# A change to a kernel

A Trainium2 kernel in Tile for eight cores. Each change is traced through the code before it is run; then its result is given, and at the end why.

## The inputs

From the reference program:

~~~python
kernel_name = 'mk_prb_d1_jaxref_r8_2c0a81'
_drawn_inputs = setup_float32
def setup_float32(seed: int=0):
    np.random.seed(seed)
    _w = jnp.asarray
    def _L0_attn_setup():
        import jax, jax.numpy as jnp
        import numpy as np
        B, L, DIM = (4, 512, 128)
        H, DQK, DV, DINNER, CHUNK = (16, 64, 64, 64, 64)
        BASE_LR, BASE_WD = (0.001, 0.9)
        key = jax.random.key(0)
        ks = jax.random.split(key, 9)
        def s(k, shape, scale):
            return jax.random.normal(k, shape, jnp.float32) * scale
        return {'x': jax.random.normal(ks[0], (B, L, DIM), jnp.float32), 'Wq': s(ks[1], (H * DQK, DIM), DIM ** (-0.5)), 'Wk': s(ks[2], (H * DQK, DIM), DIM ** (-0.5)), 'Wv': s(ks[3], (H * DV, DIM), DIM ** (-0.5)), 'Wlr': s(ks[4], (2 * H, DIM), DIM ** (-0.5)), 'Wbeta': s(ks[5], (2 * H, DIM), DIM ** (-0.5)), 'Wo': s(ks[6], (DIM, H * DV), (H * DV) ** (-0.5)), 'W_in_init': s(ks[7], (1, DINNER, H, DQK), DQK ** (-0.5)), 'W_out_init': s(ks[8], (1, DINNER, H, DV), DINNER ** (-0.5))}
    _L0_attn_in = _L0_attn_setup()
    def _L0_ffn_setup():
        import jax, jax.numpy as jnp
        import numpy as np
        TOP_P = 0.8
        B, T, H, F, E = (2, 256, 128, 512, 8)
        key = jax.random.key(0)
        k0, k1, k2, k3 = jax.random.split(key, 4)
        x = jax.random.normal(k0, (B, T, H), jnp.float32)
        Wr = jax.random.normal(k1, (H, E), jnp.float32) * 0.02
        br = jnp.zeros((E,), jnp.float32)
        W1 = jax.random.normal(k2, (E, H, F), jnp.float32) * 0.02
        b1 = jnp.zeros((E, F), jnp.float32)
        W2 = jax.random.normal(k3, (E, F, H), jnp.float32) * 0.02
        b2 = jnp.zeros((E, H), jnp.float32)
        return {'x': x, 'Wr': Wr, 'br': br, 'W1': W1, 'b1': b1, 'W2': W2, 'b2': b2}
    _L0_ffn_in = _L0_ffn_setup()
    _d = {'L0_attn_x': _L0_attn_in['x'], 'L0_attn_Wq': _L0_attn_in['Wq'], 'L0_attn_Wk': _L0_attn_in['Wk'], 'L0_attn_Wv': _L0_attn_in['Wv'], 'L0_attn_Wlr': _L0_attn_in['Wlr'], 'L0_attn_Wbeta': _L0_attn_in['Wbeta'], 'L0_attn_Wo': _L0_attn_in['Wo'], 'L0_attn_W_in_init': _L0_attn_in['W_in_init'], 'L0_attn_W_out_init': _L0_attn_in['W_out_init'], 'L0_ffn_Wr': _L0_ffn_in['Wr'], 'L0_ffn_br': _L0_ffn_in['br'], 'L0_ffn_W1': _L0_ffn_in['W1'], 'L0_ffn_b1': _L0_ffn_in['b1'], 'L0_ffn_W2': _L0_ffn_in['W2'], 'L0_ffn_b2': _L0_ffn_in['b2']}
    _x0 = _d['L0_attn_x']
    _d['L0_attn_x'] = jax.random.normal(jax.random.fold_in(jax.random.key(0), 1), (8, 1024, 128), dtype=_x0.dtype)
    del _x0
    return _d
def setup_float32(seed=0):
    import zlib
    import numpy as np
    out = dict(_drawn_inputs(seed))
    spreads = {'L0_ffn_br': (0.0, 0.382), 'L0_ffn_b1': (0.0, 0.8), 'L0_ffn_b2': (0.0, 0.267)}
    factors = {'L0_attn_Wq': 8.0,
     'L0_attn_Wk': 8.0,
     'L0_attn_Wv': 8.0,
     'L0_attn_Wlr': 8.0,
     'L0_attn_Wbeta': 8.0,
     'L0_attn_Wo': 8.0,
     'L0_attn_W_in_init': 8.0,
     'L0_attn_W_out_init': 8.0,
     'L0_ffn_W1': 2.801,
     'L0_ffn_Wr': 2.851}
    for name, (base, spread) in spreads.items():
        noise = np.random.default_rng([zlib.crc32(name.encode()), seed]).standard_normal(out[name].shape)
        drawn = base * np.exp(spread * noise) if base else spread * noise
        out[name] = jnp.asarray(drawn.astype(out[name].dtype))
    for name, factor in factors.items():
        out[name] = (out[name] * factor).astype(out[name].dtype)
    return out
def setup_inputs():
    return {k: jnp.asarray(v).astype(jnp.bfloat16) for k, v in setup_float32(0).items()}
~~~

## The kernel

This version passes the check below.

~~~python
from concourse import mybir
import concourse.bass as bass
F32 = mybir.dt.float32
BF = mybir.dt.bfloat16
FH = mybir.dt.float16
ALU = mybir.AluOpType
ACT = mybir.ActivationFunctionType
AX = mybir.AxisListType
NT = 8
NCH = 16
NE = 8
def input_shard_spec():
    return {"L0_attn_x": (("core_a", "core_b", "hbm"), None, None)}
def kernel(tc, ins, outs):
    nc = tc.nc
    out = outs[0]
    V, S, G, T = nc.vector, nc.scalar, nc.gpsimd, nc.tensor
    x_d = ins["L0_attn_x"]
    def bc(ap, n):
        sh = list(ap.shape) + [n]
        return ap.unsqueeze(len(ap.shape)).to_broadcast(sh)
    from contextlib import ExitStack
    with ExitStack() as st:
        ep = st.enter_context
        cst = ep(tc.sbuf_pool(name="cst", bufs=1))
        wk = ep(tc.sbuf_pool(name="wk", bufs=2))
        wk3 = ep(tc.sbuf_pool(name="wk3", bufs=2))
        early = ExitStack()
        tmp = early.enter_context(tc.sbuf_pool(name="tmp", bufs=1))
        pz = ep(tc.psum_pool(name="pz", bufs=1))
        po = ep(tc.psum_pool(name="po", bufs=1))
        py = ep(tc.psum_pool(name="py", bufs=1))
        pf = ep(tc.psum_pool(name="pf", bufs=2))
        dr = ep(tc.tile_pool(name="dr", bufs=1, space=bass.MemoryType.DRAM))
        def grp(gi):
            return pz.tile([128, 2, 512], F32, name=f"fl{gi}", offset=gi * 4096)
        def side(gi, w):
            return pz.tile([128, 8, 64], F32, name=f"z{w}{gi}", offset=gi * 4096 + w * 2048)
        rr = [0]
        def any_pair():
            rr[0] += 1
            return grp(rr[0] % 2)
        def pfb(shape):
            return pf.tile(shape, F32, name="pf_t", tag="f")
        x_sb = cst.tile([128, NT, 128], BF, name="x_sb")
        for h in range(2):
            nc.sync.dma_start(out=x_sb[:, h * 4:(h + 1) * 4, :],
                              in_=x_d[0, h * 512:(h + 1) * 512].rearrange("(t p) d -> p t d", p=128))
        wT = {nm: cst.tile([128, 1024], BF, name=nm + "T") for nm in ("Wk", "Wq", "Wv")}
        def load_t(nm):
            nc.sync.dma_start_transpose(out=wT[nm][:], in_=ins["L0_attn_" + nm][:, :])
        wlb = cst.tile([64, 128], BF, name="wlb")
        nc.scalar.dma_start(out=wlb[0:32, :], in_=ins["L0_attn_Wlr"][:, :])
        nc.scalar.dma_start(out=wlb[32:64, :], in_=ins["L0_attn_Wbeta"][:, :])
        wrhs = cst.tile([128, 72], BF, name="wrhs")
        nc.scalar.dma_start(out=wrhs[:, 64:72], in_=ins["L0_ffn_Wr"][:, :])
        br_b = cst.tile([128, NE], BF, name="br_b")
        nc.scalar.dma_start(out=br_b[:], in_=ins["L0_ffn_br"][:].unsqueeze(0).to_broadcast([128, NE]))
        b1r = cst.tile([NE, 512], BF, name="b1r")
        nc.scalar.dma_start(out=b1r[:], in_=ins["L0_ffn_b1"][:, :])
        b2 = cst.tile([NE, 128], BF, name="b2")
        nc.scalar.dma_start(out=b2[:], in_=ins["L0_ffn_b2"][:, :])
        load_t("Wk")
        win0 = cst.tile([64, 1024], BF, name="win0")
        nc.sync.dma_start(out=win0[:], in_=ins["L0_attn_W_in_init"][0].rearrange("a h d -> a (h d)"))
        wout0 = cst.tile([64, 1024], BF, name="wout0")
        nc.sync.dma_start(out=wout0[:], in_=ins["L0_attn_W_out_init"][0].rearrange("a h d -> a (h d)"))
        load_t("Wv")
        load_t("Wq")
        w1 = tmp.tile([128, NE, 512], BF, name="w1")
        nc.sync.dma_start(out=w1[:], in_=ins["L0_ffn_W1"].rearrange("e h f -> h e f"))
        w2 = cst.tile([128, NE, 4, 128], BF, name="w2")
        nc.sync.dma_start(out=w2[:], in_=ins["L0_ffn_W2"].rearrange("e (p t) h -> p e t h", t=4))
        woT = cst.tile([128, 8, 128], BF, name="woT")
        nc.sync.dma_start_transpose(out=woT[:], in_=ins["L0_attn_Wo"][:, :])
        ET = mybir.EngineType
        ep(tc.manual_schedule(engines={ET.PE, ET.DVE, ET.Activation, ET.Pool}))
        def misc(shape):
            rr[0] += 1
            return py.tile(shape, F32, name="y_t", tag="y") if rr[0] % 2 else po.tile(shape, F32, name="o_t", tag="ob")
        ident = cst.tile([128, 128], BF, name="ident")
        idf = cst.tile([128, 128], F32, name="idf")
        V.memset(idf[:], 1.0)
        G.affine_select(out=idf[:], in_=idf[:], compare_op=ALU.is_equal, fill=0.0, base=0,
                        pattern=[[-1, 128]], channel_multiplier=1)
        nhalf = cst.tile([128, NT], F32, name="nhalf")
        G.memset(nhalf[:], -0.5)
        ones64 = cst.tile([128, 128], BF, name="ones64")
        V.memset(ones64[:], 1.0 / 64.0)
        nmean = cst.tile([128, 128], BF, name="nmean")
        V.memset(nmean[:], -1.0 / 128.0)
        sel = cst.tile([NE, NE, 128], BF, name="sel")
        V.memset(sel[:], 1.0 / 128.0)
        ltri = cst.tile([128, NE, NE], F32, name="ltri")
        V.memset(ltri[:], 1.0)
        V.tensor_copy(out=ident[:], in_=idf[:])
        id2 = cst.tile([128, 64], BF, name="id2")
        V.tensor_copy(out=id2[0:64, :], in_=idf[0:64, 0:64])
        V.tensor_copy(out=id2[64:128, :], in_=idf[64:128, 64:128])
        st6 = cst.tile([128, NT, 6], F32, name="st6")
        mv = cst.tile([128, NT, 2], F32, name="mv")
        rstd = cst.tile([128, NT], F32, name="rstd")
        veps = cst.tile([128, NT], F32, name="veps")
        xn = cst.tile([128, NT, 128], FH, name="xn")
        xnT = cst.tile([128, 1024], FH, name="xnT")
        def stats(h):
            hs = slice(h * 4, h * 4 + 4)
            for t in range(h * 4, h * 4 + 4):
                V.bn_stats(out=st6[:, t, :], in_=x_sb[:, t, :])
            for t in range(h * 4, h * 4 + 4):
                V.bn_aggr(out=mv[:, t, :], in_=st6[:, t, :])
            V.tensor_scalar(out=veps[:, hs], in0=mv[:, hs, 1], scalar1=1e-5, scalar2=None, op0=ALU.add)
            G.tensor_tensor(out=rstd[:, hs], in0=veps[:, hs], in1=nhalf[:, hs], op=ALU.pow)
        def norm(h):
            ps = pfb([128, 512])
            for t in range(h * 4, h * 4 + 4):
                V.tensor_scalar(out=xn[:, t, :], in0=x_sb[:, t, :], scalar1=mv[:, t, 0:1], scalar2=rstd[:, t:t + 1],
                                op0=ALU.subtract, op1=ALU.mult)
                T.matmul(ps[:, (t % 4) * 128:(t % 4 + 1) * 128], lhsT=xn[:, t, :], rhs=ident[:], start=(t % 4 == 0),
                         stop=(t % 4 == 3), skip_group_check=True)
            S.activation(out=xnT[:, h * 512:(h + 1) * 512], in_=ps[:], func=ACT.Copy)
        ps = misc([128, 64])
        T.matmul(ps[:], lhsT=wlb[:], rhs=ident[0:64, 0:64], start=True, stop=True)
        stats(0)
        stats(1)
        V.tensor_copy(out=wrhs[:, 0:64], in_=ps[:])
        norm(0)
        norm(1)
        G.affine_select(out=sel[:], in_=sel[:], compare_op=ALU.is_equal, fill=0.0, base=0, pattern=[[-1, NE], [0, 128]],
                        channel_multiplier=1)
        G.affine_select(out=ltri[:], in_=ltri[:], compare_op=ALU.is_ge, fill=0.0, base=0, pattern=[[1, NE], [-1, NE]],
                        channel_multiplier=0)
        th = cst.tile([128, NT, 64], BF, name="th")
        lg = cst.tile([128, NT, NE], F32, name="lg")
        pss = []
        for h in range(2):
            ps = misc([128, 4, 128])
            pss.append(ps)
            for i in range(4):
                t = h * 4 + i
                T.matmul(ps[:, i, 0:72], lhsT=xnT[:, t * 128:(t + 1) * 128], rhs=wrhs[:], start=(i == 0), stop=(i == 3),
                         skip_group_check=True)
            V.tensor_tensor(out=lg[:, h * 4:h * 4 + 4, :], in0=ps[:, :, 64:72],
                            in1=br_b[:].unsqueeze(1).to_broadcast([128, 4, NE]), op=ALU.add)
        mx = cst.tile([128, NT], F32, name="mx")
        V.tensor_reduce(out=mx[:], in_=lg[:], axis=AX.X, op=ALU.max, negate=True)
        V.tensor_tensor(out=lg[:], in0=lg[:], in1=bc(mx[:], NE), op=ALU.add)
        for h in range(2):
            S.activation(out=th[:, h * 4:h * 4 + 4, :], in_=pss[h][:, :, 0:64], func=ACT.Tanh, scale=0.5)
        pr = cst.tile([128, NT, NE], F32, name="pr")
        S.activation(out=pr[:], in_=lg[:], func=ACT.Exp)
        qT = cst.tile([128, NCH, 8, 64], FH, name="qT")
        kT = cst.tile([128, NCH, 8, 64], FH, name="kT")
        vT = cst.tile([128, NCH, 8, 64], BF, name="vT")
        kN = cst.tile([128, NCH, 4, 128], FH, name="kN")
        vN = cst.tile([128, NCH, 4, 128], BF, name="vN")
        def silu_pair(nm, dst, h, jj):
            ps = any_pair()
            for i in range(2):
                j = jj * 2 + i
                T.matmul(ps[:, i, :], lhsT=wT[nm][:, j * 128:(j + 1) * 128], rhs=xnT[:, h * 512:(h + 1) * 512],
                         start=True, stop=True)
            S.activation(out=dst[:, h * 8:h * 8 + 8, jj * 2:jj * 2 + 2, :].rearrange("p c j n -> p j c n"),
                         in_=ps[:].rearrange("p j (c n) -> p j c n", n=64), func=ACT.Silu)
        def v_one(h, j):
            ps = pfb([128, 512])
            T.matmul(ps[:], lhsT=wT["Wv"][:, j * 128:(j + 1) * 128], rhs=xnT[:, h * 512:(h + 1) * 512], start=True, stop=True)
            V.tensor_copy(out=vT[:, h * 8:h * 8 + 8, j, :], in_=ps[:].rearrange("p (c n) -> p c n", n=64))
        def flip_dma(dst, src, c):
            nc.sync.dma_start_transpose(out=dst[:, c:c + 2].rearrange("p c a f -> p (c a) f"),
                                        in_=src[:, c:c + 2].rearrange("p c j n -> p (c j n)"))
        wdA = cst.tile([128, NCH, 2, 8], F32, name="wdA")
        rtA = cst.tile([128, NCH, 2, 8], F32, name="rtA")
        def rates(ch):
            ps = misc([128, NT, 64])
            T.matmul(ps[:], lhsT=ones64[ch * 64:ch * 64 + 64, :], rhs=th[ch * 64:ch * 64 + 64, :, :], start=True, stop=True,
                     tile_position=(ch * 64, 0))
            for h2 in range(2):
                p_ = slice(h2 * 64, h2 * 64 + 64)
                V.tensor_scalar(out=wdA[p_].rearrange("p (t c) q j -> p c t (q j)", c=2)[:, ch],
                                in0=ps[p_, :, 32:64].rearrange("p t (k b) -> p b t k", b=2)[:, h2],
                                scalar1=0.45, scalar2=0.45, op0=ALU.mult, op1=ALU.add)
                V.tensor_scalar(out=rtA[p_].rearrange("p (t c) q j -> p c t (q j)", c=2)[:, ch],
                                in0=ps[p_, :, 0:32].rearrange("p t (k b) -> p b t k", b=2)[:, h2],
                                scalar1=-0.0005, scalar2=-0.0005, op0=ALU.mult, op1=ALU.add)
        state = [None, None]
        def init_state(gi):
            state[gi] = wk.tile([128, 2, 4, 64], FH, name=f"st{gi}")
            ps = misc([128, 2, 4, 64])
            for w_, src in enumerate((win0, wout0)):
                for jl in range(4):
                    j = gi * 4 + jl
                    T.matmul(ps[:, w_, jl, :], lhsT=src[:, j * 128:(j + 1) * 128], rhs=ident[0:64, 0:64],
                             start=(w_ == 0 and jl == 0), stop=(w_ == 1 and jl == 3), skip_group_check=True)
            V.tensor_copy(out=state[gi][:], in_=ps[:])
        gtm = tmp.tile([128, NT, NE, NE], F32, name="gtm")
        eqm = tmp.tile([128, NT, NE, NE], F32, name="eqm")
        sm = cst.tile([128, NT], F32, name="sm")
        cum = cst.tile([128, NT, NE], F32, name="cum")
        fst = cst.tile([128, NT, NE], F32, name="fst")
        gateb = cst.tile([128, NT, NE], FH, name="gateb")
        gT = cst.tile([NE, 1024], FH, name="gT")
        gd = dr.tile([NE, 1024], FH, name="gd")
        gx = {(h, e): cst.tile([128, 512], FH, name=f"gx{h}_{e}") for h in range(2) for e in range(NE)}
        def route_a():
            V.tensor_reduce(out=sm[:], in_=pr[:], axis=AX.X, op=ALU.add)
            V.reciprocal(out=sm[:], in_=sm[:])
            V.tensor_tensor(out=pr[:], in0=pr[:], in1=bc(sm[:], NE), op=ALU.mult)
            pe = bc(pr[:], NE)
            pj = pr[:].unsqueeze(2).to_broadcast([128, NT, NE, NE])
            V.tensor_tensor(out=gtm[:], in0=pj, in1=pe, op=ALU.is_gt)
            V.tensor_tensor(out=eqm[:], in0=pj, in1=pe, op=ALU.is_equal)
            G.tensor_tensor(out=eqm[:].rearrange("p t e j -> p t (e j)"), in0=eqm[:].rearrange("p t e j -> p t (e j)"),
                            in1=ltri[:].rearrange("p e j -> p (e j)").unsqueeze(1).to_broadcast([128, NT, NE * NE]), op=ALU.mult)
            G.tensor_tensor(out=gtm[:], in0=gtm[:], in1=eqm[:], op=ALU.add)
            G.tensor_tensor(out=gtm[:], in0=gtm[:], in1=pj, op=ALU.mult)
        def route_b():
            V.tensor_reduce(out=cum[:], in_=gtm[:], axis=AX.X, op=ALU.add)
            V.tensor_scalar(out=cum[:], in0=cum[:], scalar1=0.8, scalar2=None, op0=ALU.is_lt)
            V.tensor_scalar(out=fst[:], in0=pr[:], scalar1=0.8, scalar2=None, op0=ALU.is_ge)
            V.tensor_tensor(out=cum[:], in0=cum[:], in1=fst[:], op=ALU.max)
            V.tensor_tensor(out=gateb[:], in0=pr[:], in1=cum[:], op=ALU.mult)
        def route_c(h):
            hs = slice(h * 512, h * 512 + 512)
            ps = misc([NE, 512])
            for i in range(4):
                T.matmul(ps[:, i * 128:(i + 1) * 128], lhsT=gateb[:, h * 4 + i, :], rhs=ident[:], start=(i == 0), stop=(i == 3),
                         skip_group_check=True)
            V.tensor_copy(out=gT[:, hs], in_=ps[:])
            nc.sync.dma_start(out=gd[:, hs], in_=gT[:, hs])
        def route_d(h):
            hs = slice(h * 512, h * 512 + 512)
            for e in range(NE):
                nc.sync.dma_start(out=gx[h, e][:], in_=gd[e:e + 1, hs].to_broadcast([128, 512]))
        xn1 = cst.tile([128, 1024], FH, name="xn1")
        w1p = cst.tile([128, NE, 512], FH, name="w1p")
        def w1_prep(e):
            ps = misc([128, 512])
            T.matmul(ps[:], lhsT=nmean[:], rhs=w1[:, e, :], start=True, stop=False)
            T.matmul(ps[:], lhsT=sel[:, e, :], rhs=b1r[:], start=False, stop=True)
            V.tensor_tensor(out=w1p[:, e, :], in0=ps[:], in1=w1[:, e, :], op=ALU.add)
        sp = [(nm, dst, h, jj) for h in range(2) for nm, dst in (("Wk", kT), ("Wq", qT)) for jj in range(4)]
        silu_pair(*sp[0])
        silu_pair(*sp[1])
        rates(0)
        rates(1)
        silu_pair(*sp[2])
        route_a()
        for h in range(2):
            G.tensor_scalar(out=xn1[:, h * 512:h * 512 + 512], in0=xnT[:, h * 512:h * 512 + 512], scalar1=1.0, scalar2=None, op0=ALU.add)
        v_one(0, 0)
        v_one(0, 1)
        silu_pair(*sp[3])
        for c in range(0, 8, 2):
            flip_dma(kN, kT, c)
        v_one(0, 2)
        v_one(0, 3)
        silu_pair(*sp[4])
        v_one(0, 4)
        v_one(0, 5)
        silu_pair(*sp[5])
        v_one(0, 6)
        v_one(0, 7)
        for c in range(0, 8, 2):
            flip_dma(vN, vT, c)
        silu_pair(*sp[6])
        init_state(0)
        init_state(1)
        silu_pair(*sp[7])
        route_b()
        route_c(0)
        route_c(1)
        route_d(0)
        rest = [lambda e=e: w1_prep(e) for e in range(4)] + [lambda j=j: v_one(1, j) for j in range(8)] + \
            [lambda e=e: w1_prep(e) for e in range(4, NE)]
        for n in range(8):
            silu_pair(*sp[8 + n])
            for f in rest[:2]:
                f()
            rest = rest[2:]
            if n == 3:
                for c in range(8, 16, 2):
                    flip_dma(kN, kT, c)
        for c in range(8, 16, 2):
            flip_dma(vN, vT, c)
        route_d(1)
        early.close()
        mp = ep(tc.sbuf_pool(name="mp", bufs=1))
        acc = cst.tile([128, NT, 128], F32, name="acc")
        mine = cst.tile([128, NT, 128], BF, name="mine")
        att = cst.tile([128, NT, 128], F32, name="att")
        HV = (0, 64)
        ulist = [(h, e, f) for h in range(2) for e in range(NE) for f in range(4)]
        fh, fr = {}, {}
        Yt = [None]
        def ffn_g(h, e):
            hs = slice(h * 512, h * 512 + 512)
            V.tensor_tensor(out=gx[h, e][:], in0=gx[h, e][:], in1=xn1[:, hs], op=ALU.mult)
        def ffn_h(u):
            if u >= len(ulist):
                return
            h, e, f = ulist[u]
            ps = pfb([128, 512])
            T.matmul(ps[:], lhsT=w1p[:, e, :].rearrange("p (a t) -> p t a", t=4)[:, f, :], rhs=gx[h, e][:],
                     start=True, stop=True)
            fh[u] = ps
        def ffn_r(u):
            if u >= len(ulist):
                return
            ht = mp.tile([128, 512], BF, name="ht", bufs=5)
            S.activation(out=ht[:], in_=fh.pop(u)[:], func=ACT.Relu)
            fr[u] = ht
        def ffn_y(u):
            if u >= len(ulist):
                return
            h, e, f = ulist[u]
            ht = fr.pop(u)
            if e == 0 and f == 0:
                Yt[0] = py.tile([128, 4, 128], F32, name="Y", tag="y")
                for i in range(4):
                    t = h * 4 + i
                    T.matmul(Yt[0][:, i, :], lhsT=ident[:], rhs=x_sb[:, t, :], start=(i == 0), stop=False, skip_group_check=True)
                    T.matmul(Yt[0][:, i, :], lhsT=gT[:, t * 128:(t + 1) * 128], rhs=b2[:], start=False, stop=False, skip_group_check=True)
            last = e == NE - 1 and f == 3
            for i in range(4):
                T.matmul(Yt[0][:, i, :], lhsT=ht[:, i * 128:(i + 1) * 128], rhs=w2[:, e, f, :], start=False, stop=last,
                         skip_group_check=True)
            if last:
                V.tensor_copy(out=acc[:, h * 4:h * 4 + 4, :], in_=Yt[0][:])
        ots = {}
        ob = po.tile([128, 2, 4, 64], F32, name="ob", tag="ob")
        class Step:
            def __init__(s, i):
                s.c, s.g = i // 2, i % 2
                s.last = s.c == NCH - 1
                s.j0 = s.g * 4
                s.B0 = s.B1 = None
            def quads(s, dst, lhs, rhs, start0):
                for b in range(4):
                    for r0 in HV:
                        T.matmul(dst(r0, b), lhsT=lhs(r0, b), rhs=rhs(r0, b), start=(start0 and b == 0), stop=(not start0 or b == 3),
                                 tile_position=(r0, r0), skip_group_check=True)
            def decay(s):
                if s.last:
                    return
                s.tm = wk.tile([128, 2, 4, 64], FH, name=f"tm{s.g}")
                G.tensor_tensor(out=s.tm[:], in0=s.S2[:], in1=bc(wdA[:, s.c, :, s.j0:s.j0 + 4], 64), op=ALU.mult)
            def z_k(s):
                s.S2 = state[s.g]
                if s.last:
                    return
                s.B0 = side(s.g, 0)
                s.quads(lambda r, b: s.B0[r:r + 64, b, :], lambda r, b: s.S2[r:r + 64, 0, b, :],
                        lambda r, b: kT[r:r + 64, s.c, s.j0 + b, :], True)
            def a_v(s):
                if not s.last:
                    s.quads(lambda r, b: s.B0[r:r + 64, 4 + b, :], lambda r, b: s.S2[r:r + 64, 1, b, :],
                            lambda r, b: vT[r:r + 64, s.c, s.j0 + b, :], False)
            def z_q(s):
                s.B1 = side(s.g, 1)
                s.quads(lambda r, b: s.B1[r:r + 64, b, :], lambda r, b: s.S2[r:r + 64, 0, b, :],
                        lambda r, b: qT[r:r + 64, s.c, s.j0 + b, :], True)
            def wo_t(s):
                s.quads(lambda r, b: s.B1[r:r + 64, 4 + b, :], lambda r, b: s.S2[r:r + 64, 1, b, :],
                        lambda r, b: id2[r:r + 64, :], False)
            def mx(s, w):
                if w == 0 and s.last:
                    return
                if w == 0:
                    s.nm, s.E, s.SM, s.R = [None] * 2, [None] * 2, [None] * 2, [None] * 2
                elif s.last:
                    s.nm, s.E, s.SM, s.R = [None] * 2, [None] * 2, [None] * 2, [None] * 2
                w //= 4
                s.nm[w] = wk.tile([128, 4], BF, name=f"nm{w}{s.g}")
                V.tensor_reduce(out=s.nm[w][:], in_=(s.B0, s.B1)[w][:, 0:4, :], axis=AX.X, op=ALU.max, negate=True)
            def neg(s, w):
                if w == 0 and s.last:
                    return
                w //= 4
                for r0 in HV:
                    T.matmul((s.B0, s.B1)[w][r0:r0 + 64, 0:4, :], lhsT=id2[r0:r0 + 64, :], rhs=bc(s.nm[w][r0:r0 + 64, :], 64), start=False,
                             stop=True, tile_position=(r0, r0), skip_group_check=True)
            def ex(s, w):
                if w == 0 and s.last:
                    return
                w //= 4
                s.E[w] = wk.tile([128, 4, 64], BF, name=f"E{w}{s.g}", bufs=2 + w)
                S.activation(out=s.E[w][:], in_=(s.B0, s.B1)[w][:, 0:4, :], func=ACT.Exp)
            def sums(s, w):
                if w == 0 and s.last:
                    return
                w //= 4
                s.SM[w] = wk.tile([128, 4], F32, name=f"SM{w}{s.g}")
                V.tensor_reduce(out=s.SM[w][:], in_=s.E[w][:], axis=AX.X, op=ALU.add, negate=True)
            def rec(s, w):
                if w == 0 and s.last:
                    return
                w //= 4
                s.R[w] = wk.tile([128, 4], BF, name=f"R{w}{s.g}")
                with nc.allow_low_precision("softmax weights are stored in bf16"):
                    V.reciprocal(out=s.R[w][:], in_=s.SM[w][:])
            def tu(s):
                if s.last:
                    return
                s.Tu = wk.tile([128, 4, 64], BF, name=f"Tu{s.g}")
                V.tensor_tensor(out=s.Tu[:], in0=s.E[0][:], in1=s.B0[:, 4:8, :], op=ALU.mult)
            def rl(s):
                if s.last:
                    return
                s.RL = wk.tile([128, 2, 4], F32, name=f"RL{s.g}")
                G.tensor_tensor(out=s.RL[:], in0=rtA[:, s.c, :, s.j0:s.j0 + 4],
                                in1=s.R[0][:].unsqueeze(1).to_broadcast([128, 2, 4]), op=ALU.mult)
            def dg(s):
                if s.last:
                    return
                s.DG = wk.tile([128, 2, 4, 64], BF, name=f"DG{s.g}")
                G.tensor_tensor(out=s.DG[:].rearrange("p a b n -> p (a b) n"), in0=id2[:].unsqueeze(1).to_broadcast([128, 8, 64]),
                                in1=bc(s.RL[:].rearrange("p a b -> p (a b)"), 64), op=ALU.mult)
            def center(s):
                if s.last:
                    return
                s.quads(lambda r, b: s.B0[r:r + 64, 4 + b, :], lambda r, b: s.R[0][r:r + 64, b:b + 1].to_broadcast([64, 64]),
                        lambda r, b: s.Tu[r:r + 64, b, :], False)
            def tc_(s):
                if s.last:
                    return
                s.Tc = wk.tile([128, 4, 64], BF, name=f"Tc{s.g}")
                V.tensor_tensor(out=s.Tc[:], in0=s.E[0][:], in1=s.B0[:, 4:8, :], op=ALU.mult)
            def wo_e(s):
                s.WO = wk.tile([128, 4, 64], BF, name=f"WO{s.g}")
                S.activation(out=s.WO[:], in_=s.B1[:, 4:8, :], func=ACT.Copy)
            def flips(s):
                if s.last:
                    return
                s.FL = grp(s.g)
                for kind in range(2):
                    for ppl in range(2):
                        for be in range(2):
                            for al in range(2):
                                b, a0, b0 = ppl * 2 + be, al * 64, be * 64
                                T.matmul(s.FL[b0:b0 + 64, al, kind * 128 + ppl * 64:kind * 128 + ppl * 64 + 64],
                                         lhsT=(s.E[0] if kind == 0 else s.Tc)[a0:a0 + 64, b, :], rhs=s.DG[a0:a0 + 64, 1 - kind, b, :],
                                         start=(kind == 0 and ppl == 0), stop=True, tile_position=(a0, b0), skip_group_check=True)
            def flip_e(s):
                if s.last:
                    return
                s.FN = wk.tile([128, 2, 256], BF, name=f"FN{s.g}")
                S.activation(out=s.FN[:], in_=s.FL[:, :, 0:256], func=ACT.Copy)
            def grad(s):
                if s.last:
                    return
                for kind in range(2):
                    src = kN if kind == 0 else vN
                    f0 = 128 - kind * 128
                    for ppl in range(2):
                        for be in range(2):
                            for al in range(2):
                                a0, b0 = al * 64, be * 64
                                c0 = 256 + kind * 128 + ppl * 64
                                T.matmul(s.FL[a0:a0 + 64, be, c0:c0 + 64],
                                         lhsT=src[b0:b0 + 64, s.c, s.g * 2 + ppl, a0:a0 + 64],
                                         rhs=s.FN[b0:b0 + 64, al, f0 + ppl * 64:f0 + ppl * 64 + 64],
                                         start=False, stop=True, tile_position=(b0, a0), skip_group_check=True)
            def upd(s):
                if s.last:
                    return
                s.nS = wk.tile([128, 2, 4, 64], FH, name=f"st{s.g}")
                state[s.g] = s.nS
                V.tensor_tensor(out=s.nS[:].rearrange("p w (a b) d -> p (w a) b d", a=2),
                                in0=s.tm[:].rearrange("p w (a b) d -> p (w a) b d", a=2),
                                in1=s.FL[:, :, 256:512].rearrange("p b (a d) -> p a b d", a=4), op=ALU.add)
            def pq(s):
                s.Pq = wk.tile([128, 4, 64], BF, name=f"Pq{s.g}")
                G.tensor_tensor(out=s.Pq[:], in0=s.E[1][:], in1=bc(s.R[1][:], 64), op=ALU.mult)
            def o_mm(s):
                s.o = ob[:, s.g]
                for b in range(4):
                    for r0 in HV:
                        T.matmul(s.o[r0:r0 + 64, b, :], lhsT=s.WO[r0:r0 + 64, b, :], rhs=s.Pq[r0:r0 + 64, b, :],
                                 start=True, stop=True, tile_position=(r0, r0), skip_group_check=True)
            def o_e(s):
                if s.c % 2 == 0 and s.g == 0:
                    ots[s.c // 2] = wk.tile([128, 8, 128], BF, name="oT")
                S.activation(out=ots[s.c // 2][:, s.j0:s.j0 + 4, (s.c % 2) * 64:(s.c % 2) * 64 + 64], in_=s.o, func=ACT.Copy, scale=-1.0)
            def proj(s):
                if s.c % 2 == 0 or s.g == 0:
                    return
                t = s.c // 2
                ps = pfb([128, 128])
                for j in range(8):
                    T.matmul(ps[:], lhsT=ots[t][:, j, :], rhs=woT[:, j, :], start=(j == 0), stop=(j == 7))
                V.tensor_copy(out=att[:, t, :], in_=ps[:])
        ORDER = [('ce', 1), ('u', 2), ('rl', 1), ('rc4', 2), ('zk', 0), ('tc', 1), ('av', 0), ('dg', 1), ('zq', 0),
                 ('fl', 1), ('gx', 2), ('mx0', 0), ('tm', 0), ('pq', 2), ('r1', 1), ('wot', 0), ('om', 3), ('r2', 1),
                 ('ng0', 0), ('h1', 0), ('sm4', 1), ('y2', 2), ('mx4', 0), ('ng4', 0), ('fe', 1), ('gr', 1), ('ex0', 0),
                 ('sm0', 0), ('y1', 1), ('ex4', 0), ('oe', 3), ('ot', 3), ('h2', 0), ('we', 0), ('rc0', 0), ('tu', 0)]
        table = dict(
            zk=Step.z_k, av=Step.a_v, zq=Step.z_q, wot=Step.wo_t, mx0=lambda s: s.mx(0), mx4=lambda s: s.mx(4),
            ng0=lambda s: s.neg(0), ng4=lambda s: s.neg(4), ex0=lambda s: s.ex(0), ex4=lambda s: s.ex(4),
            sm0=lambda s: s.sums(0), sm4=lambda s: s.sums(4), rc0=lambda s: s.rec(0), rc4=lambda s: s.rec(4),
            tu=Step.tu, rl=Step.rl, dg=Step.dg, ce=Step.center, tc=Step.tc_, tm=Step.decay, we=Step.wo_e, pq=Step.pq,
            om=Step.o_mm, oe=Step.o_e, ot=Step.proj,
            fl=Step.flips, fe=Step.flip_e, gr=Step.grad, u=Step.upd)
        NH = 2 * NCH
        F0 = 2
        plan = {F0 + k: [2 * k, 2 * k + 1] for k in range(len(ulist) // 2)}
        fop = dict(h=ffn_h, r=ffn_r, y=ffn_y)
        ffn_g(0, 0)
        steps = [Step(i) for i in range(NH)]
        for i in range(NH + F0 + 4):
            for op, lag in ORDER:
                k = i - lag
                if op == "gx":
                    for u in plan.get(i, []):
                        if u % 4 == 0 and u + 4 < len(ulist):
                            ffn_g(*ulist[u + 4][:2])
                elif op[0] in "hry" and op[1] in "12":
                    us = plan.get(k, [])
                    w = int(op[1]) - 1
                    for u in (us[0:1] if w == 0 else us[1:]):
                        fop[op[0]](u)
                elif 0 <= k < NH:
                    table[op](steps[k])
        for hh in range(2):
            V.tensor_tensor(out=mine[:, hh * 4:hh * 4 + 4], in0=att[:, hh * 4:hh * 4 + 4], in1=acc[:, hh * 4:hh * 4 + 4], op=ALU.add)
            every = mp.tile([128, 8, 512], BF, name="every")
            with tc.collective(replica_groups=[list(range(8))], shared_outs=[every[:]], sems=1) as cc:
                (recv,) = cc.sems
                cc.remote_dma_broadcast_einops(every[:], mine[:, hh * 4:hh * 4 + 4].rearrange("p t d -> p (t d)"), remote_sem=recv, repeat="R p f -> S p R f")
                cc.wait_inc(recv, 16, acquire=[every[:]])
            for r in range(8):
                nc.sync.dma_start(out=out[r, hh * 512:(hh + 1) * 512].rearrange("(t p) d -> p t d", p=128), in_=every[:, r].rearrange("p (t d) -> p t d", t=4))
~~~

## The check

Each version is built for the chip and then run in the instruction-level simulator with its race detector on. The run must end, and the outputs must be finite and agree with the reference within bounds. A version can fail by a data race, a semaphore race, a deadlock, NaN or inf, wrong values, a read of memory that it has not written, or a refusal by the build. The simulator fills memory that was never written with NaN and refuses most reads of bytes that still belong to an earlier tile. Tile gives a tile its slot at its first write; tiles of one tag take their slots in the order in which the code first writes them, while other ready work may be reordered; a deadlock over slots is found when the kernel is built.

## Change 1, to the kernel above

~~~diff
--- before.py
+++ after.py
@@ -61,13 +61,13 @@
         b2 = cst.tile([NE, 128], BF, name="b2")
         nc.scalar.dma_start(out=b2[:], in_=ins["L0_ffn_b2"][:, :])
         load_t("Wk")
-        win0 = cst.tile([64, 1024], BF, name="win0")
+        win0 = tmp.tile([64, 1024], BF, name="win0")
         nc.sync.dma_start(out=win0[:], in_=ins["L0_attn_W_in_init"][0].rearrange("a h d -> a (h d)"))
-        wout0 = cst.tile([64, 1024], BF, name="wout0")
+        wout0 = tmp.tile([64, 1024], BF, name="wout0")
         nc.sync.dma_start(out=wout0[:], in_=ins["L0_attn_W_out_init"][0].rearrange("a h d -> a (h d)"))
         load_t("Wv")
         load_t("Wq")
-        w1 = tmp.tile([128, NE, 512], BF, name="w1")
+        w1 = cst.tile([128, NE, 512], BF, name="w1")
         nc.sync.dma_start(out=w1[:], in_=ins["L0_ffn_W1"].rearrange("e h f -> h e f"))
         w2 = cst.tile([128, NE, 4, 128], BF, name="w2")
         nc.sync.dma_start(out=w2[:], in_=ins["L0_ffn_W2"].rearrange("e (p t) h -> p e t h", t=4))
@@ -87,16 +87,22 @@
         G.memset(nhalf[:], -0.5)
         ones64 = cst.tile([128, 128], BF, name="ones64")
         V.memset(ones64[:], 1.0 / 64.0)
-        nmean = cst.tile([128, 128], BF, name="nmean")
-        V.memset(nmean[:], -1.0 / 128.0)
+        cmat = cst.tile([128, 128], BF, name="cmat")
+        V.memset(cmat[:], -1.0 / 128.0)
         sel = cst.tile([NE, NE, 128], BF, name="sel")
         V.memset(sel[:], 1.0 / 128.0)
         ltri = cst.tile([128, NE, NE], F32, name="ltri")
         V.memset(ltri[:], 1.0)
         V.tensor_copy(out=ident[:], in_=idf[:])
+        wup = misc([128, 512])
+        def warm(n, w=512):
+            for _ in range(n):
+                T.matmul(wup[:, 0:w], lhsT=ones64[:], rhs=ones64[:, 0:1].to_broadcast([128, w]), start=True, stop=True)
+        warm(8)
         id2 = cst.tile([128, 64], BF, name="id2")
         V.tensor_copy(out=id2[0:64, :], in_=idf[0:64, 0:64])
         V.tensor_copy(out=id2[64:128, :], in_=idf[64:128, 64:128])
+        V.tensor_tensor(out=cmat[:], in0=cmat[:], in1=ident[:], op=ALU.add)
         st6 = cst.tile([128, NT, 6], F32, name="st6")
         mv = cst.tile([128, NT, 2], F32, name="mv")
         rstd = cst.tile([128, NT], F32, name="rstd")
@@ -118,6 +124,7 @@
                                 op0=ALU.subtract, op1=ALU.mult)
                 T.matmul(ps[:, (t % 4) * 128:(t % 4 + 1) * 128], lhsT=xn[:, t, :], rhs=ident[:], start=(t % 4 == 0),
                          stop=(t % 4 == 3), skip_group_check=True)
+                warm(1, 256)
             S.activation(out=xnT[:, h * 512:(h + 1) * 512], in_=ps[:], func=ACT.Copy)
         ps = misc([128, 64])
         T.matmul(ps[:], lhsT=wlb[:], rhs=ident[0:64, 0:64], start=True, stop=True)
@@ -234,51 +241,47 @@
                 nc.sync.dma_start(out=gx[h, e][:], in_=gd[e:e + 1, hs].to_broadcast([128, 512]))
         xn1 = cst.tile([128, 1024], FH, name="xn1")
         w1p = cst.tile([128, NE, 512], FH, name="w1p")
-        def w1_prep(e):
-            ps = misc([128, 512])
-            T.matmul(ps[:], lhsT=nmean[:], rhs=w1[:, e, :], start=True, stop=False)
+        def w1_prep(e, act=False):
+            ps = (pfb if act else misc)([128, 512])
+            T.matmul(ps[:], lhsT=cmat[:], rhs=w1[:, e, :], start=True, stop=False)
             T.matmul(ps[:], lhsT=sel[:, e, :], rhs=b1r[:], start=False, stop=True)
-            V.tensor_tensor(out=w1p[:, e, :], in0=ps[:], in1=w1[:, e, :], op=ALU.add)
+            if act:
+                S.activation(out=w1p[:, e, :], in_=ps[:], func=ACT.Copy)
+            else:
+                V.tensor_copy(out=w1p[:, e, :], in_=ps[:])
         sp = [(nm, dst, h, jj) for h in range(2) for nm, dst in (("Wk", kT), ("Wq", qT)) for jj in range(4)]
-        silu_pair(*sp[0])
-        silu_pair(*sp[1])
-        rates(0)
-        rates(1)
-        silu_pair(*sp[2])
-        route_a()
-        for h in range(2):
-            G.tensor_scalar(out=xn1[:, h * 512:h * 512 + 512], in0=xnT[:, h * 512:h * 512 + 512], scalar1=1.0, scalar2=None, op0=ALU.add)
-        v_one(0, 0)
-        v_one(0, 1)
-        silu_pair(*sp[3])
-        for c in range(0, 8, 2):
-            flip_dma(kN, kT, c)
-        v_one(0, 2)
-        v_one(0, 3)
-        silu_pair(*sp[4])
-        v_one(0, 4)
-        v_one(0, 5)
-        silu_pair(*sp[5])
-        v_one(0, 6)
-        v_one(0, 7)
-        for c in range(0, 8, 2):
-            flip_dma(vN, vT, c)
-        silu_pair(*sp[6])
-        init_state(0)
-        init_state(1)
-        silu_pair(*sp[7])
-        route_b()
-        route_c(0)
-        route_c(1)
-        route_d(0)
-        rest = [lambda e=e: w1_prep(e) for e in range(4)] + [lambda j=j: v_one(1, j) for j in range(8)] + \
-            [lambda e=e: w1_prep(e) for e in range(4, NE)]
-        for n in range(8):
-            silu_pair(*sp[8 + n])
-            for f in rest[:2]:
+        extra = {
+            1: [lambda: rates(0), lambda: rates(1)],
+            2: [route_a, lambda: init_state(0)],
+            3: [lambda: v_one(0, 0), lambda: init_state(1)],
+            4: [lambda: v_one(0, 1), lambda: w1_prep(0)],
+            5: [lambda: v_one(0, 2), lambda: v_one(0, 3)],
+            6: [lambda: v_one(0, 4), lambda: v_one(0, 5)],
+            7: [lambda: v_one(0, 6)],
+            8: [lambda: v_one(0, 7), lambda: w1_prep(1)],
+            9: [route_b, lambda: v_one(1, 0)],
+            10: [lambda: v_one(1, 1)],
+            11: [lambda: route_c(0), lambda: route_c(1), lambda: v_one(1, 2)],
+            12: [lambda: v_one(1, 3), lambda: v_one(1, 4)],
+            13: [lambda: v_one(1, 5)],
+            14: [lambda: v_one(1, 6), lambda: w1_prep(2)],
+            15: [lambda: v_one(1, 7), lambda: w1_prep(3)]}
+        for n in range(16):
+            silu_pair(*sp[n])
+            for f in extra.get(n, []):
                 f()
-            rest = rest[2:]
+            if n == 2:
+                for h in range(2):
+                    G.tensor_scalar(out=xn1[:, h * 512:h * 512 + 512], in0=xnT[:, h * 512:h * 512 + 512], scalar1=1.0, scalar2=None,
+                                    op0=ALU.add)
             if n == 3:
+                for c in range(0, 8, 2):
+                    flip_dma(kN, kT, c)
+            if n == 8:
+                for c in range(0, 8, 2):
+                    flip_dma(vN, vT, c)
+            if n == 11:
+                route_d(0)
                 for c in range(8, 16, 2):
                     flip_dma(kN, kT, c)
         for c in range(8, 16, 2):
@@ -511,6 +514,9 @@
             for op, lag in ORDER:
                 k = i - lag
                 if op == "gx":
+                    if i < F0:
+                        w1_prep(4 + 2 * i, True)
+                        w1_prep(5 + 2 * i, True)
                     for u in plan.get(i, []):
                         if u % 4 == 0 and u + 4 < len(ulist):
                             ffn_g(*ulist[u + 4][:2])
~~~

### Trace

1. Hunks in order.
   - `win0` and `wout0` move to `tmp`, and `w1` moves to `cst`.
   - `nmean` becomes `cmat`. A `wup` PSUM tile and `warm` matmuls appear, and `cmat` gains `ident`.
   - `norm` gets `warm(1, 256)` after each transpose.
   - `w1_prep` uses `cmat`, copies instead of adding, and has an `act` path through `pf` and ScalarE.
   - The projection phase becomes one loop over 16 with the `extra` table.
   - The main loop calls `w1_prep(4..7, True)` at `i` = 0 and 1.

2. Space, in bytes per partition.
   - `cst`: inputs without W1 total 20160 (`x_sb` 2048, three `wT` 6144, `wlb` 256, `wrhs` padded to 160, `br_b` to 32, `b1r` 1024, `b2` 256, `w2` 8192, `woT` 2048).
   - Constants and statistics total 4064, `xn` and `xnT` 4096, `th`/`lg`/`mx`/`pr` 1568, and five q/k/v arrays 81920.
   - `wdA`+`rtA` take 2048, routing smalls 672, `gT` 2048, `gx` 16384, `xn1`+`w1p` 10240, and `acc`/`mine`/`att` 10240. That gives 153440, and `w1` at 8192 makes 161632.
   - `wk`: per group, eight 2-buffered tiles take 12288, E0 1024, E1 1536 and smalls 448, so 15296. Two groups plus `oT` 4096 give 34688.
   - `mp`: `ht` 5×1024 and `every` 8192 give 13312. `tmp` is now 2048+2048+2048+2048 = 8192 and is closed before `mp` opens.
   - The peak is 161632+34688+13312 = 209632. The Trainium skill's SBUF page gives about 208 KiB usable, which leaves about 3,200. The fit is close but holds.

3. Do any readers of `tmp` run after `early.close()`? `init_state(0)` and `init_state(1)` read `win0`/`wout0` at n = 2 and 3. `route_a` touches `gtm`/`eqm` at n = 2, and `route_b` reads `gtm` at n = 9. All precede the close. The late `w1_prep(4..7)` reads `w1`, which is now in `cst` and still alive. The swap of pools matches the moved calls.

4. Is `cmat` complete before use, and is its value right? `V.memset(cmat[:], -1.0 / 128.0)` comes first, then `V.tensor_copy(out=ident[:], ...)`, then the in-place add of `ident`. The off-diagonal is -1/128 and the diagonal 127/128, both exact in bf16. The matrix is symmetric, so `lhsT=cmat` yields w1 minus its mean over the 128 rows, in fp32. The second matmul adds b1/128 through `sel`. The old result was the -mean matmul plus b1/128, then `+ w1` in the add. The new `tensor_copy` must not add `w1` again, and it does not. Values agree up to fp32 order. Operands are bf16 in SBUF on VectorE with the same start partition.

5. Is `warm` legal? The output is `wup[:, 0:512]` fp32, 2048 bytes, one bank. `lhsT=ones64[:]` is 128×128. The moving operand is a zero-step `[128, 512]` view in SBUF, with 128 contraction rows on both operands. `ones64` is written by `V.memset` above. The result is finite and never read. Each call has `start=True`, which per the PSUM page of the Trainium skill clears bits across the output's whole bank. `wup` sits in the `py` bank, whereas the open transpose groups of `norm` are in `pf`. The transposes at t = 1, 2, 3 use `start=False` in the `pf` bank, whose bits `warm` does not touch.

6. Does `wup` collide with later tiles of tag `y`? `rr` counts both `misc` and `any_pair`. `wup` is rr = 1, odd, so `py`. The `wlb` transpose is rr = 2, `po`. Then come `norm(0)` and `norm(1)` with their eight warms. `pss[0]` is rr = 3, `py`, first written after the last warm in program order, and also by PE. `pss[1]` is rr = 4, `po`, after `V.tensor_copy(out=wrhs[:, 0:64], in_=ps[:])` has read the tile there. No `y` tile is asked for while `wup` is in use, so no cycle forms.

7. The slot sequence in the loop.
   - n = 0: silu rr = 5, group 1. n = 1: rr = 6, group 0; `rates(0)` 7 in `y`, `rates(1)` 8 in `ob`, both after the Tanh reads of `pss`.
   - n = 2: silu 9; `init_state(0)` 10, `ob`. n = 3: silu 11; `init_state(1)` 12, `ob`. n = 4: silu 13; `w1_prep(0)` 14, `ob`.
   - n = 8: silu 18; `w1_prep(1)` 19, `y`. n = 11: silu 22; `route_c` 23 `y` and 24 `ob`.
   - n = 14: silu 27; `w1_prep(2)` 28, `ob`. n = 15: silu 29; `w1_prep(3)` 30, `ob`.

   Repeated use of one slot or group only waits: each function evacuates its tile before the next request in program order, and the four engines are in `manual_schedule`. The later `ob` and `Y` tiles follow all of these.

8. Are all pieces produced before their consumers?
   - `sp[0..3]` is kT half 0, and its flips are at n = 3. `sp[8..11]` is kT half 1, flipped at n = 11.
   - `v_one(0, j)`: 0 at n = 3, 1 at 4, 2–3 at 5, 4–5 at 6, 6 at 7, 7 at 8. The flips at n = 8 come after the `extra` calls.
   - `v_one(1, j)`: 0 at 9, 1 at 10, 2 at 11, 3–4 at 12, 5 at 13, 6 at 14, 7 at 15. Flips follow the loop.
   - `route_b` at 9 precedes `route_c` at 11, and `route_d(0)` at 11 comes after `extra`. `route_d(1)` remains after the loop. `xn1` is written at n = 2, before `ffn_g(0, 0)`.

   Nothing is missing from the table.

9. The late `w1_prep`. At i = 0 the `gx` branch runs whatever its lag, giving e = 4 and 5; at i = 1, e = 6 and 7. Each takes a `pf` slot, does two matmuls and a ScalarE Copy into `w1p`. `ffn_h` first takes `pf` at i = 2, and `proj` first at i = 6, so no held `fh` tile competes. The first reader of `w1p[:, 4]` is u = 16, in `plan` at i = 10. ScalarE may read fp32 PSUM and write fp16 SBUF. Using `pfb` rather than `misc` matters here, since `ob` and `Y` own the other banks by then.

10. `mp` over the old `tmp` bytes: `ht` and `every` overlay `win0`, `wout0`, `gtm` and `eqm`, whose last accesses are on PE and VectorE at n ≤ 9. Tile's releases cover each accessor, and `every` is declared in `shared_outs` of the collective. The part of `mp` above 8192 overlays nothing.

11. Weighing: no fault was found. The riskiest new access is the long-lived `wup` written from inside `norm`. It closes on the `misc` parity, with `pss[0]` as the next `y` tile after `norm(1)`. The remaining doubt is the margin of about 3,200 bytes and any builder check that the printed lines do not show. The forecast is that the version should pass.

Verdict before the run: it passes the check (chance of passing: 90 in 100).

### Result

The version passed the check.

## Why change 1 passed

A near version deadlocked:

~~~text
concourse.bass_interp.DeadlockException: Deadlock detected!
Tile pf_t_867 (needed by I-868, InstMatmult from kernel.py::246) is waiting for a slot of tag 'f' of pool 'pf' (bufs=2); all of that tag's slots are held by pf_t_766, pf_t_798.
If the tiles on a line above must be live at the same time, raise bufs= for their tag or give some of them another tag.
Core 0, ins I-869, InstMatmult from kernel.py::247 deadlocked waiting for instruction I-868, InstMatmult from kernel.py::246 to start in instruction I-869
Core 0, ins I-870, InstActivation from kernel.py::249 deadlocked waiting for instruction I-869, InstMatmult from kernel.py::247 to complete in instruction I-870
[cut]
~~~

From that version to this one:

~~~diff
--- before.py
+++ after.py
@@ -515,6 +515,7 @@
                 k = i - lag
                 if op == "gx":
-                    if i in (3, 5, 7, 9):
-                        w1_prep((i + 5) // 2, True)
+                    if i < F0:
+                        w1_prep(4 + 2 * i, True)
+                        w1_prep(5 + 2 * i, True)
                     for u in plan.get(i, []):
                         if u % 4 == 0 and u + 4 < len(ulist):
~~~

The place most likely to break is the two-slot tag `f` of pool `pf`, shared by `norm`, `v_one`, `ffn_h`, `proj` and now `w1_prep(e, True)`.

In `ORDER`, `h1` and `h2` have lag 0, while `r1` and `r2`, whose Relu empties those tiles, have lag 1 and stand after `gx`. From i = 2 to the last entry of `plan`, both slots are full when the next i reaches `gx`.

The near version called `w1_prep((i + 5) // 2, True)` at i = 3. The tiles of u = 0 and u = 1 were then live. The message shows it: `pf_t_867` waits for a slot, held by `pf_t_766` and `pf_t_798`. They are those two: tiles and instructions share one count (`pf_t_867`, I-868), and counting what the code makes from the tile of `h1` at i = 2, 766, gives 798 for the tile of `h2` and 867 for that of `w1_prep(4, True)`. I-868 and I-869 are the two `w1_prep` matmuls and I-870 its Copy. The Relus that would free a slot come later in the code, behind that Copy on ScalarE under `manual_schedule`.

Here `if i < F0:` places the calls at i = 0 and 1. `plan` starts at i = 2, so no `ffn_h` tile is live, and each Copy frees its slot. The rule, a tile waits until one of its tag's slots is free, comes from the message.

On a chip. No chip run of this version is shown, and a pass in the simulator leaves that open.

The trace in hindsight. The forecast was right. Step 9 decided it: "`ffn_h` first takes `pf` at i = 2", so no held `fh` tile competes. Step 11 nevertheless ranked `wup` as the riskiest access.

Step 9 is false in "since `ob` and `Y` own the other banks by then": both tiles are first written at i = 3 (`om` with lag 3, `y1` with lag 1), so at i = 0 and 1 neither holds its slot.

Step 10 is false in "whose last accesses are on PE and VectorE": `eqm` is last read by `G.tensor_tensor` in `route_a`, on GpSimd.

The sums of step 2 recount to 209632 bytes and a margin of about 3,200. The pass settles the doubts over that margin and over unseen builder checks.

To carry over. When a change adds a PSUM tile of a shared tag inside a software-pipelined loop, list the tiles of that tag already live at that point of the order. Check that a slot is freed by an instruction that does not stand behind the new tile's own reader on the same engine.
